# A change to a kernel

A Trainium2 kernel in raw Bass. Each change is traced through the code before it is run; then its result is given, and at the end why.

## The inputs

From the reference program:

~~~python
kernel_name = 'mk_gnn_preln_d2_gnn_r32_90ce99'
~~~

The reference program's inputs, by name, type and shape:

~~~text
x: float32 [3125, 128]
src: int32 [53125]
dst: int32 [53125]
edge_attr_64: float32 [53125, 64]
edge_weight: float32 [53125]
L0_gnn_W_lin: float32 [128, 128]
L0_gnn_b_lin: float32 [128]
L0_gnn_W_edge: float32 [64, 128]
L0_gnn_b_edge: float32 [128]
L1_gnn_W1: float32 [128, 128]
L1_gnn_b1: float32 [128]
L1_gnn_W2: float32 [128, 128]
L1_gnn_b2: float32 [128]
~~~

## The kernel

This version passes the check below. Parts that the changes do not touch are left out, as marked.

~~~python
from contextlib import ExitStack
import concourse.bass as bass
from concourse import mybir
F32 = mybir.dt.float32
BF16 = mybir.dt.bfloat16
I32 = mybir.dt.int32
ALU = mybir.AluOpType
ACT = mybir.ActivationFunctionType
P = 128
BANK = 512
def build_graph_layers(nc, x, src, dst, edge_attr, edge_weight, W_lin, b_lin, W_edge, b_edge,
                       W1, b1, W2, b2, out):
    N, D = x.shape
    E, DE = edge_attr.shape
    T = -(-N // P)
    NP = T * P
    NR = N - (T - 1) * P
    C = -(-E // P)
    ER = E - (C - 1) * P
    K = 4
    PL = C // K
    LROW = K * P
    LR = E - (PL - 1) * LROW
    DX = DE + 2
# ... lines 25 to 27 left out
    TC = T + 1
# ... lines 29 to 32 left out
    STG = 4
    NSTG = 4
    UNIT = STG * NSTG
    UNITS = C // UNIT
# ... lines 37 to 40 left out
    with ExitStack() as ctx:
        def sb(name, shape, dt=F32):
            return ctx.enter_context(nc.sbuf_tensor(name, shape, dt))
        def sem(name):
            return ctx.enter_context(nc.semaphore(name))
# ... lines 46 to 53 left out
        arena = sb("arena", [P, 4 * NP])
        rows = arena[:, :].rearrange("p (a m n) -> p a m n", a=2, m=2)
        wslot = arena[:, :].rearrange("p (k n) -> p k n", k=4)
        iota_n = arena[:, 0:NP]
        onehot = arena[:, NP:3 * NP].rearrange("p (k n) -> p k n", k=2)
# ... lines 59 to 64 stand in the diff
        metaP = sb("metaP", [P, 3, C])
        edge_acc = sb("edge_acc", [P, T, DX])
        last_row = sb("last_row", [P, NR])
        ohd = sb("ohd", [P, 4, P])
        ohs = sb("ohs", [P, 4, P])
# ... lines 70 to 72 left out
        iotaF = sb("iotaF", [P, P])
        iotaD = sb("iotaD", [P, P])
        pcol = sb("pcol", [P, 1])
        ident = sb("ident", [P, P])
        identB = sb("identB", [P, P], BF16)
        triB = sb("triB", [P, P], BF16)
        pick = sb("pick", [P, 2 * T - 1], BF16)
        spread = sb("spread", [T, T, P], BF16)
        zeros = sb("zeros", [P, BANK])
        ones_col = sb("ones_col", [P, 1])
        listI = sb("listI", [P, 2, LROW + 1], I32)
        listF = sb("listF", [P, 3, LROW])
        scratch = sb("scratch", [P, 9 * C])
        ti = scratch[:, 0:3 * C].bitcast(I32).rearrange("p (k c) -> p k c", k=3)
        tf = scratch[:, 3 * C:9 * C].rearrange("p (k c) -> p k c", k=6)
        parts = [scratch[:, q * (NP // 2):(q + 1) * (NP // 2)].bitcast(BF16) for q in range(2)]
        parts.append(sumT[:, 0:NP // 2].bitcast(BF16))
        shiB = sb("shiB", [P, C], BF16)
        dhiB = sb("dhiB", [P, C], BF16)
        cumB = sb("cumB", [T, C], BF16)
        before = sb("before", [P, C])
# ... lines 94 to 99 stand in the diff
        bufF = sb("bufF", [1, T])
        bufI = sb("bufI", [1, T], I32)
        unitF = sb("unitF", [1, T])
        unitI = sb("unitI", [1, T + 1], I32)
        flagI = sb("flagI", [1, 1], I32)
        slotF = sb("slotF", [P, 2, 3])
        slotI = sb("slotI", [P, 2, 1], I32)
# ... lines 107 to 126 left out
        acc = psum("acc", [P, 8 * BANK])
# ... lines 128 to 136 left out
        pos_ready = sem("pos_ready")
        meta_kept = sem("meta_kept")
        lists_taken = sem("lists_taken")
        edge_w_t = sem("edge_w_t")
        first_part = sem("first_part")
        rest_ready = sem("rest_ready")
        second_part = sem("second_part")
        ln_shift = sem("ln_shift")
# ... lines 145 to 151 stand in the diff
        hi_ready = sem("hi_ready")
        oh_src_ready = sem("oh_src_ready")
        oh_dst_ready = sem("oh_dst_ready")
        tot_done = sem("tot_done")
        cum_ready = sem("cum_ready")
        rank_done = sem("rank_done")
        rank_taken = sem("rank_taken")
# ... lines 159 to 178 left out
        stage_in = [sem(f"stage_in{k}") for k in range(NSTG)]
        scattered = [sem(f"scattered{k}") for k in range(NSTG)]
# ... lines 181 to 189 left out
        parts_ready = sem("parts_ready")
# ... lines 191 to 206 left out
        deg_safe = sem("deg_safe")
        deg_sqrt = sem("deg_sqrt")
        out_done = sem("out_done")
        dve_chain = sem("dve_chain")
        fast_chain = sem("fast_chain")
# ... lines 212 to 218 stand in the diff
        STORES = 4
        EDGE_ADDS = (4, 8, 12, 16, 20)
        FROM = 3
        ADD = 1
        PIECES = 6 * 2 * 3
        def pieces_at(j):
            twos = PIECES - (TC - FROM)
            first = max(0, j - FROM) + min(max(0, j - FROM), twos)
            return list(range(first, first + (1 if j - FROM >= twos else 2))) if j >= FROM else []
# ... lines 228 to 255 left out
        def _(sp):
            full = (PL - 1) * LROW
            def load_rows(to, a, done):
# ... lines 259 to 261 left out
                sp.dma_start(to[PL - 1:PL, 0:LR], a[full:E].rearrange("(p n) -> p n", p=1)).then_inc(done, 16)
# ... lines 263 to 278 left out
            sp.dma_start(b1s[:, :], b1.rearrange("(a d) -> a d", a=1).broadcast_to([P, D])).then_inc(weights_in, 16)
            sp.dma_start(b2s[:, :], b2.rearrange("(a d) -> a d", a=1).broadcast_to([P, D])).then_inc(weights_in, 16)
            def stage_edges(unit, k):
                row = unit * (UNIT * P) + k * (STG * P)
                sp.dma_start(stage[:, k, :, 0:DE],
                             edge_attr[bass.ds(row, STG * P), :].rearrange("(c p) f -> p c f", p=P)).then_inc(stage_in[k], 16)
            def stage_meta(unit, k):
                sp.dma_start(stage[:, k, :, DE:ROW],
                             metaX[:, bass.ds(unit * UNIT + k * STG, STG), :]).then_inc(stage_in[k], 16)
            for k in range(NSTG):
                stage_edges(0, k)
            sp.wait_ge(pos_ready, 1)
            for k in range(NSTG):
                stage_meta(0, k)
            for n in range(FIRST):
                for k in range(NSTG):
# ... lines 295 to 300 stand in the diff
                    if last:
                        at = (C - STG) * P
                        sp.dma_start(stage[:, k, 0:STG - 1, 0:DE],
                                     edge_attr[at:(C - 1) * P, :].rearrange("(c p) f -> p c f", p=P)).then_inc(stage_in[k], 16)
                        sp.dma_start(stage[0:ER, k, STG - 1, 0:DE], edge_attr[(C - 1) * P:E, :]).then_inc(stage_in[k], 16)
# ... lines 306 to 308 left out
                def refill(n, ks):
                    for k in ks:
                        sp.wait_ge(scattered[k], n * (16 * STG) + 16 * STG)
                        stage_load(n + 1, k)
                def next_units(first, end):
                    with sp.If(first < end):
                        with sp.Fori(first, end) as n:
                            refill(n, range(NSTG))
                def unit(t):
# ... lines 318 to 324 stand in the diff
                def tile_records(t, par):
                    first, end = unit(t), unit(t + 1)
                    with sp.If(first < end):
                        next_units(first, end - 1)
                        held = sp.value_load(heldI[0:1, bass.ds(t, 1)], min_val=1, max_val=NSTG)
                        for k in range(NSTG):
# ... lines 331 to 339 left out
                ends = [sp.value_load(tailI[0:1, q:q + 1], min_val=1, max_val=2 * NSTG) for q in range(2)]
                for n in range(2 * NSTG):
                    k = n % NSTG
                    sp.wait_ge(scattered[k], (UNITS - 1 + n // NSTG) * 16 * STG)
                    if n < NSTG:
                        stage_load(UNITS - 1, k, last=(k == NSTG - 1))
                    for q, end in enumerate(ends):
# ... lines 347 to 350 left out
                sp.wait_ge(sum_done, 1)
                for r in range(2):
                    def load_weights(q, c):
                        k = slot_of(r, c)
                        sp.wait_ge(w_used, q * 4 + (c + 1 + r * T))
# ... lines 356 to 362 stand in the diff
                with sp.Fori(0, HALF - 1) as i:
                    for k in range(2):
                        sp.wait_ge(chunk_done, 2 * i + k + 1)
                        sp.dma_start(erow[:, k, 0:DE], edge_attr[bass.ds(i * (2 * P) + k * P, P), :]).then_inc(erow_in[k], 16)
                sp.wait_ge(chunk_done, C - 1)
# ... lines 368 to 376 left out
            for g in range(NB):
                sp.wait_ge(rows_done, 2 * NB + g + 1)
                lo, hi = group(g)[0], group(g)[-1] + 1
                if hi == T:
                    sp.dma_start(out[(T - 1) * P:N, :], z_sb[0:NR, T - 1, :]).then_inc(out_done, 16)
                else:
                    sp.dma_start(out[lo * P:hi * P, :].rearrange("(t p) f -> p t f", p=P), z_sb[:, lo:hi, :]).then_inc(out_done, 16)
            sp.wait_ge(out_done, 16 * NB)
        @block.gpsimd
        def _(pool):
            tail = LEAD // 32 * 32
            pool.memset(listI[tail:P, 0, LR:LROW + 1], -1).then_inc(list_pads, 1)
            pool.memset(listI[tail:P, 1, LR:LROW + 1], N - 1).then_inc(list_pads, 1)
            pool.memset(listF[tail:P, 2, LR:LROW], 0.0).then_inc(list_pads, 1)
            pool.wait_ge(list_pads, 3)
            pool.iota(iotaF[:, :], [[1, P]], base=0, channel_multiplier=0,
                      allow_small_or_imprecise_dtypes=True).then_inc(pool_consts, 1)
            pool.iota(pcol[:, :], [[0, 1]], base=0, channel_multiplier=1,
                      allow_small_or_imprecise_dtypes=True).then_inc(pool_consts, 1)
            pool.memset(rec[:, 1, :, :], 0.0).then_inc(rec_zero, 1)
# ... lines 397 to 418 stand in the diff
                        for c in range(STG):
                            scatter(k, c)
                for k in range(NSTG):
                    pool.wait_ge(stage_in[k], UNITS * 32 + (16 if k == NSTG - 1 else 0))
                    for c in range(STG):
                        scatter(k, c, ER if k == NSTG - 1 and c == STG - 1 else P)
            with pool.Else():
# ... lines 426 to 428 left out
                for r in range(3):
                    pool.wait_ge(table_out, 16 * (r + 1))
                    with pool.Fori(0, HALF) as i:
                        for k in range(2):
                            pool.wait_ge(idx_ready, 2 * i + k + 1 + r * C)
                            pool.wait_ge(msg_ready, 2 * i + k + 1 + r * C)
                            pool.sem_inc(pool_turn, 1)
                            pool.indirect_dma_start(
                                out=gath[:, k, :], out_offset=None, in_=table[:, :],
# ... lines 438 to 454 stand in the diff
            act.wait_ge(ln_var, 1)
            act.activation(std[:, :], std[:, :], ACT.Sqrt).then_inc(ln_std, 1)
            act.wait_ge(ln_shift, 1)
            for t in range(T):
                ins = act.activation(z_sb[:, t, :], x_sb[:, t, :], ACT.Relu, bias=shift[:, t:t + 1], scale=rstd[:, t:t + 1])
            ins.then_inc(z_ready, 1)
            def copy_sums(r, dstT, n):
                for b, (lo, hi) in enumerate(banks):
                    act.wait_ge(sum_done, r * NB + b + 1)
                    act.activation(dstT[0:n, lo:hi], acc[0:n, lo:hi], ACT.Copy).then_inc(sum_copied, 1)
            fast = sorted_fits(act)
            with act.If(fast):
                def weigh(tt, u):
# ... lines 468 to 470 left out
                    act.wait_ge(ohd_ready, tt * (2 * TC) + u + 1)
                    act.activation(ohw[:, s, :], ohs[:, s, :], ACT.Copy,
                                   scale=rec[:, (u // TC) % 2, j, DE + 1:DE + 2]).then_inc(ohw_ready, 1)
                AHEAD = 2
                def take_last(t):
                    act.wait_ge(last_added, t)
                    act.activation(last_row[:, :], work[0][:, 3 * P:3 * P + NR], ACT.Copy).then_inc(last_taken, 1)
                def store_row(tt, par, q):
                    if q == 0:
                        act.wait_ge(row_ready, tt * 2 + (par + 1))
                    cols = slice(q * N // STORES, (q + 1) * N // STORES)
                    act.dma_start(wmat[bass.ds(tt * (2 * P) + par * P, P), cols], rows[:, par, 1, cols]).then_inc(w_out[par], 16)
                def tile(tt, par):
# ... lines 484 to 486 left out
                    for j in range(TC):
# ... lines 488 to 498 left out
                        act.wait_ge(built, tt * (2 * TC) + (u + 5))
                        if j == 4 and not first:
                            take_last(tt * 2 + par)
                        if j == TC - 1:
                            act.activation(second[:, par, 0:2 * P], work[j % 2][:, 0:2 * P], ACT.Copy).then_inc(rec_free, 1)
                            act.activation(second[:, par, 2 * P:2 * P + DX], work[j % 2][:, 2 * P:2 * P + DX],
                                           ACT.Copy).then_inc(evac, 1)
# ... lines 506 to 509 left out
                        act.activation(edge_row[:, par, j, :], work[j % 2][:, 2 * P:2 * P + DX], ACT.Copy).then_inc(evac, 1)
                rows_z = z_sb[:, :, :].rearrange("p t f -> p (t f)")
                act.wait_ge(z_ready, 1)
                for q in range(PIECE):
                    at = slice(q * NP // PIECE, (q + 1) * NP // PIECE)
                    act.activation(parts[0][:, at], rows_z[:, at], ACT.Copy).then_inc(first_part, 1)
                for q in range(PIECE):
                    at = slice(q * NP // PIECE, (q + 1) * NP // PIECE)
                    act.wait_ge(rest_ready, q + 1)
                    act.activation(parts[1][:, at], rows_z[:, at], ACT.Copy).then_inc(second_part, 1)
                act.sem_inc(rec_free, 2)
# ... lines 521 to 528 left out
                for g, (lo, hi) in enumerate(banks):
                    if g < NB - 1:
                        act.activation(sumT[:, lo:hi], acc[:, lo:hi], ACT.Copy).then_inc(sum_copied, 1)
                    act.wait_ge(edge_t, g + 1)
                    act.activation(edgeT[0:DX, lo:hi], work[g % 2][0:DX, 0:hi - lo], ACT.Copy).then_inc(sum_copied, 1)
                    if g == 1:
                        act.wait_ge(w_out[0], 16 * STORES * (T // 2 + 1))
                        act.sem_inc(w_stored, 1)
                act.wait_ge(sum_copied, 2 * NB - 1)
                act.sem_inc(sum_copied, 1)
# ... lines 539 to 564 left out
        def _(pe):
            def turn_list(f):
                for k in range(K):
                    mm = pe.transpose(acc[:, (4 + f) * BANK + k * PL:(4 + f) * BANK + (k + 1) * PL],
                                      listF[0:PL, f, k * P:(k + 1) * P], ident[0:PL, 0:PL])
                return mm
            pe.wait_ge(ident_set, 1)
            pe.wait_ge(lists_f, 2)
            turn_list(0)
            turn_list(1).then_inc(lists_t, 1)
# ... lines 575 to 601 stand in the diff
            pe.wait_ge(pairs_copied, 1)
            for g in range(G):
                mm = pe.matmul(acc[0:T, 4 * BANK:4 * BANK + T], ident[0:G * T, g * T:(g + 1) * T],
                               cnt[0:G * T, g * T:(g + 1) * T], start=(g == 0), stop=(g == G - 1))
            mm.then_inc(count_done, 1)
            pe.wait_ge(rowsum_ready, 1)
            pe.matmul(acc[0:1, 6 * BANK:6 * BANK + T], rowsum[:, :], upto[:, :], start=True,
                      stop=True).then_inc(cum_done, 1)
            pe.wait_ge(bad_ready, 1)
            pe.matmul(acc[0:1, 6 * BANK + 64:6 * BANK + 65], bad[:, 2:3], ones_col[:, :], start=True, stop=True).then_inc(bad_done, 1)
            def clear_sums(n, bs):
                for lo, hi in bs:
                    pe.matmul(acc[0:n, lo:hi], zeros[:, 0:n], zeros[:, 0:hi - lo], start=True, stop=False,
                              skip_group_check=True)
            def chunk_sums(r):
                n = DX if r == 0 else P
                clear_sums(n, banks)
                with pe.Fori(0, HALF) as i:
                    for k in range(2):
# ... lines 621 to 628 left out
                        for lo, hi in banks:
                            mm = pe.matmul(acc[0:n, lo:hi], lhs, onehot[:, k, lo:hi], start=False, stop=False,
                                           skip_group_check=True)
                        mm.then_inc(chunk_done, 1)
                if r >= 2:
                    for t in range(T):
                        mm = pe.matmul(acc[:, t * P:(t + 1) * P], z_sb[:, t, :], ident[:, :], start=False,
                                       stop=False, skip_group_check=True)
                else:
                    mm = pe.matmul(acc[0:n, NP - P:NP], zeros[:, 0:n], zeros[:, 0:P], start=False, stop=False,
                                   skip_group_check=True)
                mm.then_inc(sum_done, 1)
                pe.wait_ge(sum_done, r * NB + 1)
                pe.sem_inc(sum_done, NB - 1)
            def project(r, g):
                for t in group(g):
                    cols = slice(t * P, (t + 1) * P)
                    mm = pe.matmul(acc[:, cols], sumT[:, cols], (wl, w1, w2)[r][:, :], start=True, stop=(r > 0))
                    if r == 0:
                        mm = pe.matmul(acc[:, cols], edgeT[0:DX, cols], we[0:DX, :], start=False, stop=True)
                mm.then_inc(proj_done, 1)
            fast = sorted_fits(pe)
            with pe.If(fast):
# ... lines 652 to 658 stand in the diff
                    lo = n // 3 * (BANK // 2)
                    hi = lo + BANK // 2
                    return pe.matmul(acc[:, lo:hi], parts[n % 3][:, bass.ds(t * P, P)], upper_half(rows[:, par, 0, lo:hi]),
                                     start=False, stop=False, skip_group_check=True)
                def sum_row_last(t, par):
                    for q in range(3):
                        mm = pe.matmul(work[0][:, 3 * P:3 * P + NR], parts[q][:, bass.ds(t * P, P)],
                                       upper_half(rows[:, par, 0, 6 * BANK:N]), start=(q == 0), stop=(q == 2),
                                       skip_group_check=True)
                    return mm
                def chunk(tt, par, j):
                    u = par * TC + j
                    s, b = u % 4, work[j % 2]
                    if j in WEIGHED:
                        pe.wait_ge(ohd_ready, tt * (2 * TC) + (u + 1))
                    else:
                        pe.wait_ge(ohw_ready, tt * (2 * BY_ACT) + (par * BY_ACT + j + 1 - sum(w < j for w in WEIGHED)))
# ... lines 676 to 681 stand in the diff
                            mm.then_inc(row_summed, 1)
                    if not isinstance(tt, int) or tt * 2 * TC + u >= 2:
                        pe.wait_ge(evac, tt * (2 * TC) + (u - 1))
                    if j == 4 and not (isinstance(tt, int) and tt == 0 and par == 0):
                        sum_row_last(tt * 2 + (par - 1), 1 - par)
                    n = nodes_of(j)
                    pe.matmul(b[:, 0:n], upper_half(ohd[:, s, :]), upper_half(ohs[:, s, 0:n]), start=True, stop=True,
                              skip_group_check=True)
                    for piece in pieces[1:]:
                        sum_row(tt * 2 + (par - 1), 1 - par, piece)
                    pe.matmul(b[:, P:P + n], ohd[:, s, :], ohw[:, s, 0:n], start=True, stop=(j < TC - 1),
                              skip_group_check=True)
                    if j == TC - 1:
                        pe.matmul(b[:, P:2 * P], identB[:, :], identB[:, :], start=False, stop=True, skip_group_check=True)
                    pe.matmul(b[:, 2 * P:2 * P + DX], ohs[:, s, :], rec[:, par, j, 0:DX], start=True, stop=True,
                              skip_group_check=True).then_inc(built, 1)
# ... lines 698 to 703 left out
                pe.wait_ge(evac, T * TC)
                sum_row_last(T - 1, 0).then_inc(row_summed, 1)
                pe.wait_ge(row_summed, T + 2)
                pe.sem_inc(sum_done, 2 * NB)
                pe.sem_inc(w_used, 4)
                pe.wait_ge(weights_in, 16 * 8)
                pe.wait_ge(bias_sum, 1)
                def turn_edges(g):
                    if g >= 2:
                        pe.wait_ge(sum_copied, 2 * g - 2)
                    for t in group(g):
                        mm = pe.transpose(work[g % 2][0:DX, (t % 4) * P:(t % 4 + 1) * P], edge_acc[:, t, :], ident[:, :])
                    mm.then_inc(edge_t, 1)
# ... lines 717 to 724 left out
            with pe.Else():
# ... lines 726 to 729 left out
                for t in range(T):
                    mm = pe.matmul(acc[:, 7 * BANK + t:7 * BANK + t + 1], edgeT[0:DX, t * P:(t + 1) * P], sel[0:DX, :],
                                   start=True, stop=True)
                mm.then_inc(deg_done, 1)
# ... lines 734 to 737 left out
            for r in range(1, 3):
                with pe.If(fast):
                    def weigh_tile(q, c):
# ... lines 741 to 744 left out
                        for b, (lo, hi) in enumerate(banks):
                            hi = min(hi, N)
# ... lines 747 to 749 left out
                            mm = pe.matmul(acc[:, lo:hi], hslot[:, k, :], wslot[:, k, lo:hi], start=first,
                                           stop=False, skip_group_check=True)
                            if isinstance(q, int) and t == T - 1:
                                mm.then_inc(sum_done, 1)
                        if not (isinstance(q, int) and t == T - 1):
                            mm.then_inc(w_used, 1)
                        else:
                            pe.wait_ge(sum_done, (r + 2) * NB)
                            pe.sem_inc(w_used, 1)
# ... lines 759 to 767 left out
        def _(dve):
            def chained(done):
                count = [0]
                def link(ins):
                    count[0] += 1
                    ins.then_inc(done, 1)
                    dve.wait_ge(done, count[0])
                return link
            link, link_fast, link_general = chained(dve_chain), chained(fast_chain), chained(general_chain)
            def wide(col):
                return col.unsqueeze(2).broadcast_to([P, T, D])
            def variances():
                dve.tensor_scalar(std[:, :], mv[:, :, 1], EPS, None, ALU.add).then_inc(ln_var, 1)
            dve.wait_ge(pool_consts, 2)
            dve.tensor_scalar(ident[:, :], iotaF[:, :], pcol[:, :], None, ALU.is_equal).then_inc(ident_set, 1)
            dve.tensor_scalar(identB[:, :], iotaF[:, :], pcol[:, :], None, ALU.is_equal)
            dve.tensor_scalar(triB[:, :], iotaF[:, :], pcol[:, :], None, ALU.is_gt)
            dve.tensor_scalar(pick[:, :], iotaF[:, 0:2 * T - 1], float(T - 1), None, ALU.is_equal)
# ... lines 786 to 866 stand in the diff
            for t in range(T):
                last = dve.bn_stats(stats[:, t, :], x_sb[:, t, :])
            link(last)
            for t in range(T):
                last = dve.bn_aggr(mv[:, t, :], stats[:, t, :])
            link(last)
# ... lines 873 to 875 left out
            dve.scalar_tensor_tensor(out=shift[:, :], in0=mv[:, :, 0], scalar=-1.0, in1=rstd[:, :],
                                     op0=ALU.mult, op1=ALU.mult).then_inc(ln_shift, 1)
            dve.wait_ge(pairs_done, 1)
            dve.tensor_copy(cnt[0:G * T, :], acc[0:G * T, 5 * BANK:5 * BANK + G * T]).then_inc(pairs_copied, 1)
            dve.wait_ge(count_done, 1)
            dve.tensor_reduce(rowsum[:, :], acc[0:T, 4 * BANK:4 * BANK + T], mybir.AxisListType.X, ALU.add).then_inc(rowsum_ready, 1)
            link(dve.scalar_tensor_tensor(out=cnt[0:T, 0:T], in0=ident[0:T, 0:T], scalar=-float(P),
                                          in1=acc[0:T, 4 * BANK:4 * BANK + T], op0=ALU.mult, op1=ALU.add))
            link(dve.tensor_reduce(bad[0:T, 1:2], cnt[0:T, 0:T], mybir.AxisListType.X, ALU.max))
            link(dve.tensor_scalar(bad[0:T, 1:2], bad[0:T, 1:2], -float(P), 0.0, ALU.add, ALU.max))
            link(dve.tensor_tensor(bad[:, 2:3], bad[:, 0:1], bad[:, 1:2], ALU.add))
# ... lines 887 to 893 stand in the diff
            dve.tensor_scalar(unitI[:, 1:T + 1], unitI[:, 1:T + 1], (UNIT * P).bit_length() - 1, None, ALU.arith_shift_right)
            link(dve.tensor_scalar(bufI[:, :], bufI[:, :], (STG * P).bit_length() - 1, None, ALU.arith_shift_right))
            dve.tensor_scalar(tailI[:, :], bufI[:, T - 3:T - 1], -(UNITS - 2) * NSTG, 1, ALU.add, ALU.max)
            link(dve.scalar_tensor_tensor(out=heldI[:, :], in0=unitI[:, 1:T + 1], scalar=-float(NSTG), in1=bufI[:, :],
                                          op0=ALU.mult, op1=ALU.add))
            dve.tensor_scalar(heldI[:, :], heldI[:, :], NSTG, 1, ALU.add, ALU.max)
            link(dve.tensor_scalar(unitF[:, 0:1], unitI[:, T - 3:T - 2], float(UNITS - 2), None, ALU.is_gt))
            link(dve.tensor_tensor(bad[0:1, 2:3], bad[0:1, 2:3], unitF[:, 0:1], ALU.add))
            dve.tensor_tensor(bad[:, 2:3], bad[:, 2:3], bad[:, 3:4], ALU.add).then_inc(bad_ready, 1)
            dve.wait_ge(bad_done, 1)
            dve.tensor_scalar(flagI[:, :], acc[0:1, 6 * BANK + 64:6 * BANK + 65], 0.0, None, ALU.is_equal).then_inc(flag_ready, 1)
            dve.wait_ge(weights_in, 16 * 8)
            dve.tensor_tensor(we[DE:DE + 1, :], we[DE:DE + 1, :], be[DE:DE + 1, :], ALU.add).then_inc(bias_sum, 1)
            def take_slots(n, i, k):
                dve.tensor_copy(slotF[:, k, :], metaP[:, :, bass.ds(2 * i + k, 1)].rearrange("p f a -> p (f a)")).then_inc(ew_ready, 1)
            def one_hot(k):
                dve.tensor_scalar(onehot[:, k, :], iota_n, slotF[:, k, 0:1], None, ALU.is_equal).then_inc(oh_ready, 1)
            def weigh_rows(r):
                with dve.Fori(0, HALF) as i:
                    for k in range(2):
# ... lines 914 to 916 left out
                        dve.tensor_copy(slotI[:, k, :], metaP[:, 1, bass.ds(2 * i + k, 1)]).then_inc(idx_ready, 1)
                        dve.wait_ge(ew_ready, n + (r + 1) * C)
                        one_hot(k)
                        dve.wait_ge(gath_in[k], i * 16 + 16 + r * HALF * 16)
                        dve.tensor_scalar(msg[:, k, :], gath[:, k, :], ones_col[:, :] if r == 0 else slotF[:, k, 2:3],
# ... lines 922 to 927 stand in the diff
                for q in range(PIECE):
                    at = slice(q * NP // PIECE, (q + 1) * NP // PIECE)
                    dve.wait_ge(first_part, q + 1)
                    dve.tensor_tensor(rowsF[:, at], rowsF[:, at], parts[0][:, at], ALU.subtract).then_inc(rest_ready, 1)
                for q in range(PIECE):
                    at = slice(q * NP // PIECE, (q + 1) * NP // PIECE)
                    dve.wait_ge(second_part, q + 1)
                    last = dve.tensor_tensor(parts[2][:, at], rowsF[:, at], parts[1][:, at], ALU.subtract)
                last.then_inc(parts_ready, 1)
                dve.sem_inc(edge_added, 2)
                dve.sem_inc(last_added, 1)
                def one_hots(tt, u):
                    par, j, s = (u // TC) % 2, u % TC, u % 4
                    r = rec[:, par, j, :]
                    if j == 0:
                        dve.wait_ge(rec_in[par], tt * 16 + (16 + 16 * (u // (2 * TC))))
                    dve.wait_ge(built, tt * (2 * TC) + (u + 1))
# ... lines 945 to 964 left out
                def add_second(t, par):
                    dve.wait_ge(evac, t * TC + TC)
                    at = rows[:, par, :, bass.ds(t * P, P)]
                    dve.tensor_tensor(at, at, second[:, par, 0:2 * P].rearrange("p (m n) -> p m n", m=2),
                                      ALU.add).then_inc(row_ready, 1)
                    at = edge_acc[:, bass.ds(t, 1), :].rearrange("p a f -> p (a f)")
                    dve.wait_ge(edge_added, t + 2)
                    dve.tensor_tensor(at, at, second[:, par, 2 * P:2 * P + DX], ALU.add).then_inc(second_added, 1)
# ... lines 973 to 1008 left out
            def proj(g):
                lo, hi = banks[g]
# ... lines 1011 to 1013 left out
            for g in range(NB + 1):
# ... lines 1015 to 1018 left out
                if g:
                    dve.wait_ge(rows_done, g)
                    for t in group(g - 1):
                        last = dve.bn_stats(stats[:, t, :], x_sb[:, t, :])
# ... lines 1023 to 1028 left out
            for t in group(NB - 1):
                last = dve.bn_aggr(mv[:, t, :], stats[:, t, :])
# ... lines 1031 to 1046 left out
            def scale_back(r, g):
                dve.wait_ge(proj_done, r * NB + g + 1)
                for t in group(g):
                    last = dve.scalar_tensor_tensor(out=z_sb[:, t, :], in0=acc[:, t * P:(t + 1) * P], scalar=dinv[:, t:t + 1],
# ... lines 1051 to 1079 left out
~~~

## The check

Each version is built for the chip and then run in the instruction-level simulator with its race detector on. The run must end, and the outputs must be finite and agree with the reference within bounds. A version can fail by a data race, a semaphore race, a deadlock, NaN or inf, wrong values, a read of memory that it has not written, or a refusal by the build. The simulator fills memory that was never written with NaN and refuses most reads of bytes that still belong to an earlier tile.

## Change 1, to the kernel above

~~~diff
--- before.py
+++ after.py
@@ -59,6 +59,7 @@
         arena_b = arena[:, :].bitcast(BF16)
         oh_src = arena_b[:, 0:T * C].rearrange("p (j c) -> p j c", j=T)
         oh_dst = arena_b[:, T * C:2 * T * C]
+        dst_by_chunk = oh_dst.rearrange("p (c t) -> p c t", t=T)
         rec = sb("rec", [P, 2, TC, REC])
         stage = sb("stage", [P, NSTG, STG, ROW])
         metaX = sb("metaX", [P, C, MX])
@@ -94,6 +95,9 @@
         bad = sb("bad", [P, 4])
         cnt = sb("cnt", [P, 5 * T])
         rowsum = sb("rowsum", [T, 1])
+        carry = sb("carry", [T, 1])
+        far = sb("far", [P, 1])
+        iotaB = sb("iotaB", [P, T], BF16)
         upto = sb("upto", [T, T])
         heldI = sb("heldI", [1, T], I32)
         tailI = sb("tailI", [1, 2], I32)
@@ -145,7 +149,9 @@
         ident_set = sem("ident_set")
         pool_consts = sem("pool_consts")
         consts = sem("consts")
-        zeros_out = sem("zeros_out")
+        spread_set = sem("spread_set")
+        zeros_first = sem("zeros_first")
+        zeros_rest = sem("zeros_rest")
         bias_sum = sem("bias_sum")
         lists_f = sem("lists_f")
         lists_t = sem("lists_t")
@@ -212,7 +218,13 @@
         general_chain = sem("general_chain")
         pool_turn = sem("pool_turn")
         HALF = C // 2
-        FIRST = 1
+        FIRST = 3
+        EARLY = (FIRST + 1) * UNIT
+        PARTS = ((0, EARLY), (EARLY, C))
+        ZFIRST = 8
+        G = 5
+        PAIRS = [(c, min(C, c + 20 * G)) for c in range(0, C - 20, 20 * G)]
+        PAIRS[-1] = (PAIRS[-1][0], C)
         PIECE = 5
         WEIGHED = range(2, TC, 3)
         BY_ACT = TC - len(WEIGHED)
@@ -295,6 +307,7 @@
                     sp.wait_ge(scattered[k], (n + 1) * 16 * STG)
                     stage_edges(n + 1, k)
                     stage_meta(n + 1, k)
+            sp.wait_ge(pos_ready, 2)
             fast = sorted_fits(sp)
             with sp.If(fast):
                 def stage_load(unit, k, last=False):
@@ -318,7 +331,8 @@
                     return sp.value_load(unitI[0:1, bass.ds(t, 1)], min_val=0, max_val=UNITS - 2)
                 def load_records(t, par):
                     if par:
-                        sp.wait_ge(zeros_out, 16 * T)
+                        sp.wait_ge(zeros_first, 16 * ZFIRST)
+                        sp.wait_ge(zeros_rest, 16 * (T - ZFIRST))
                     sp.wait_ge(rec_free, t + 1)
                     at = records[bass.ds(t * (P * TC), P * TC), :].rearrange("(p j) r -> p j r", p=P)
                     sp.dma_start(rec[:, par, :, :], at).then_inc(rec_in[par], 16)
@@ -356,7 +370,8 @@
                         sp.dma_start(wslot[:, k, 0:N], wmat[bass.ds(q * (4 * P) + c * P, P), :]).then_inc(w_in[k], 16)
                     weight_tiles(sp, load_weights)
             with sp.Else():
-                sp.wait_ge(zeros_out, 16 * T)
+                sp.wait_ge(zeros_first, 16 * ZFIRST)
+                sp.wait_ge(zeros_rest, 16 * (T - ZFIRST))
                 for k in range(NSTG):
                     sp.wait_ge(stage_in[k], 32 * (FIRST + 1))
                 sp.wait_ge(gen_consts, 2)
@@ -397,22 +412,22 @@
             pool.memset(x_sb[:, T - 1, :], 0.0).then_inc(pads_set, 1)
             pool.memset(we[:, :], 0.0).then_inc(pads_set, 1)
             pool.memset(ones_col[:, :], 1.0).then_inc(pool_consts, 1)
-            pool.memset(zeros[:, :], 0.0).then_inc(pool_consts, 1)
             pool.memset(metaX[:, :, 0], 1.0).then_inc(pool_consts, 1)
-            pool.memset(edge_acc[:, :, :], 0.0).then_inc(pool_consts, 1)
             def scatter(k, c, n=P):
                 pool.indirect_dma_start(
                     out=records[:, :], out_offset=bass.IndirectOffsetOnAxis(
                         ap=stage[0:n, k, c, REC:ROW].bitcast(I32), axis=0),
                     in_=stage[0:n, k, c, 0:REC], in_offset=None).then_inc(scattered[k], 16)
-            pool.wait_ge(zeros_out, 16 * T)
-            for k in range(NSTG):
-                pool.wait_ge(stage_in[k], 32)
-                for c in range(STG):
-                    scatter(k, c)
+            pool.wait_ge(zeros_first, 16 * ZFIRST)
+            for n in range(FIRST):
+                for k in range(NSTG):
+                    pool.wait_ge(stage_in[k], n * 32 + 32)
+                    for c in range(STG):
+                        scatter(k, c)
             fast = sorted_fits(pool)
             with pool.If(fast):
-                with pool.Fori(1, UNITS - 1) as n:
+                pool.wait_ge(zeros_rest, 16 * (T - ZFIRST))
+                with pool.Fori(FIRST, UNITS - 1) as n:
                     for k in range(NSTG):
                         pool.wait_ge(stage_in[k], n * 32 + 32)
                         pool.sem_inc(pool_turn, 1)
@@ -438,17 +453,19 @@
                                 in_offset=bass.IndirectOffsetOnAxis(ap=slotI[:, k, :], axis=0)).then_inc(gath_in[k], 16)
         @block.scalar
         def _(act):
+            act.wait_ge(ident_set, 1)
+            act.activation(spread[:, :, :], ident[0:T, 0:T].unsqueeze(2).broadcast_to([T, T, P]), ACT.Copy).then_inc(spread_set, 1)
             act.wait_ge(rec_zero, 1)
             for t in range(T):
                 act.dma_start(records[t * P * TC:(t + 1) * P * TC, :].rearrange("(p j) r -> p j r", p=P),
-                              rec[:, 1, :, :]).then_inc(zeros_out, 16)
+                              rec[:, 1, :, :]).then_inc(zeros_first if t < ZFIRST else zeros_rest, 16)
             def keep_list(f):
                 act.activation(metaP[:, f, :].rearrange("p (l k) -> p l k", k=K),
                                acc[:, (4 + f) * BANK:(4 + f) * BANK + K * PL].rearrange("p (k l) -> p l k", k=K), ACT.Copy)
-            act.wait_ge(lists_taken, 1)
+            act.wait_ge(lists_taken, 3)
             for f in range(2):
                 keep_list(f)
-            act.wait_ge(lists_taken, 2)
+            act.wait_ge(lists_taken, 4)
             act.activation(metaP[:, 2, :].rearrange("p (l k) -> p l k", k=K),
                            acc[:, 6 * BANK:6 * BANK + K * PL].rearrange("p (k l) -> p l k", k=K),
                            ACT.Copy).then_inc(meta_kept, 1)
@@ -575,27 +592,28 @@
             pe.wait_ge(edge_w_in, 16 * 3)
             turn_list(2).then_inc(edge_w_t, 1)
             pe.wait_ge(consts, 1)
-            pe.wait_ge(pool_consts, 6)
-            tot = acc[0:T, 7 * BANK:7 * BANK + C]
-            for j in range(T):
-                pe.wait_ge(oh_src_ready, j + 1)
-                mm = pe.matmul(tot, pick[:, T - 1 - j:2 * T - 1 - j], oh_src[:, j, :], start=(j == 0), stop=(j == T - 1))
-            mm.then_inc(tot_done, 1)
-            pe.wait_ge(cum_ready, 1)
-            for j in range(T):
-                if j >= 4:
-                    pe.wait_ge(rank_taken, j - 3)
-                o = acc[:, (j % 4) * BANK:(j % 4) * BANK + C]
-                pe.matmul(o, triB[:, :], oh_src[:, j, :], start=True, stop=False)
-                pe.matmul(o, spread[:, j, :], cumB[:, :], start=False, stop=True).then_inc(rank_done, 1)
-            G = 5
+            pe.wait_ge(spread_set, 1)
+            for q, (lo, hi) in enumerate(PARTS):
+                tot = acc[0:T, 7 * BANK + lo:7 * BANK + hi]
+                for j in range(T):
+                    pe.wait_ge(oh_src_ready, q * T + j + 1)
+                    mm = pe.matmul(tot, pick[:, T - 1 - j:2 * T - 1 - j], oh_src[:, j, lo:hi], start=(j == 0), stop=(j == T - 1))
+                mm.then_inc(tot_done, 1)
+                pe.wait_ge(cum_ready, q + 1)
+                for j in range(T):
+                    if q * T + j >= 4:
+                        pe.wait_ge(rank_taken, q * T + j - 3)
+                    o = acc[:, (j % 4) * BANK:(j % 4) * BANK + hi - lo]
+                    pe.matmul(o, triB[:, :], oh_src[:, j, lo:hi], start=True, stop=False)
+                    pe.matmul(o, spread[:, j, :], cumB[:, lo:hi], start=False, stop=True).then_inc(rank_done, 1)
             pairs = acc[0:G * T, 5 * BANK:5 * BANK + G * T].rearrange("p (c j) -> p c j", c=G)
             src_by_chunk = oh_src.rearrange("p j c -> p c j")
-            pe.wait_ge(oh_dst_ready, 1)
             pe.wait_ge(meta_kept, 1)
-            for q in range(C // G):
-                pe.matmul(pairs, oh_dst[:, q * G * T:(q + 1) * G * T], src_by_chunk[:, q * G:(q + 1) * G, :],
-                          start=(q == 0), stop=False, skip_group_check=True)
+            for n, (lo, hi) in enumerate(PAIRS):
+                pe.wait_ge(oh_dst_ready, n + 1)
+                for c in range(lo, hi - G + 1, G):
+                    pe.matmul(pairs, oh_dst[:, c * T:(c + G) * T], src_by_chunk[:, c:c + G, :],
+                              start=(c == 0), stop=False, skip_group_check=True)
             mm = pe.matmul(pairs[0:T, 0, :], oh_dst[:, (C - 1) * T:C * T], src_by_chunk[:, C - 1, :],
                            start=False, stop=True, skip_group_check=True)
             mm.then_inc(pairs_done, 1)
@@ -652,7 +670,6 @@
                 pe.sem_inc(built, 4)
                 pe.sem_inc(row_summed, 2)
                 clear_sums(P, banks[:6])
-                pe.wait_ge(parts_ready, 1)
                 def sum_row(t, par, n):
                     if n == 0:
                         pe.wait_ge(row_ready, t + 1)
@@ -676,6 +693,8 @@
                     pieces = []
                     if not (isinstance(tt, int) and tt == 0 and par == 0):
                         pieces = pieces_at(j)
+                    if isinstance(tt, int) and tt == 0 and par == 1 and j == FROM:
+                        pe.wait_ge(parts_ready, 1)
                     for n in pieces[:1]:
                         mm = sum_row(tt * 2 + (par - 1), 1 - par, n)
                         if n == PIECES - 1:
@@ -786,81 +805,88 @@
             dve.tensor_scalar(upto[:, :], iotaF[0:T, 0:T], pcol[0:T, :], None, ALU.is_ge)
             dve.tensor_scalar(sel[:, :], pcol[:, :], float(DE + 1), None, ALU.is_equal)
             dve.tensor_scalar(iotaD[:, :], iotaF[:, :], 1.0, None, ALU.add)
+            dve.tensor_copy(iotaB[:, :], iotaF[:, 0:T])
+            dve.memset(zeros[:, :], 0.0)
+            dve.memset(carry[:, :], 0.0).then_inc(consts, 1)
             dve.wait_ge(lists_in, 16 * 6)
             for f in range(2):
                 dve.tensor_copy(listF[0:PL, f, :], listI[0:PL, f, 0:LROW]).then_inc(lists_f, 1)
-            dve.tensor_scalar(spread[:, :, :], iotaF[0:T, 0:T].unsqueeze(2).broadcast_to([T, T, P]), pcol[0:T, :], None,
-                              ALU.is_equal).then_inc(consts, 1)
-            dve.wait_ge(lists_t, 1)
             S_HI, D_HI, WR, POS, S_LO, D_LO = range(6)
-            for f in range(2):
-                last = dve.tensor_copy(ti[:, f, :].rearrange("p (l k) -> p l k", k=K),
-                                       acc[:, (4 + f) * BANK:(4 + f) * BANK + K * PL].rearrange("p (k l) -> p l k", k=K))
-            link(last)
-            dve.sem_inc(lists_taken, 1)
-            dve.tensor_scalar(ti[:, 2, :], ti[:, 0, :], 7, None, ALU.arith_shift_right)
-            link(dve.tensor_scalar(listI[:, 0, 0:C], ti[:, 1, :], 7, None, ALU.arith_shift_right))
-            dve.tensor_copy(shiB[:, :], ti[:, 2, :])
-            dve.tensor_copy(dhiB[:, :], listI[:, 0, 0:C])
-            dve.tensor_copy(tf[:, S_HI, :], ti[:, 2, :]).then_inc(hi_ready, 1)
-            dve.tensor_copy(tf[:, D_HI, :], listI[:, 0, 0:C]).then_inc(hi_ready, 1)
-            dve.wait_ge(hi_ready, 2)
-            for j in range(T):
-                dve.tensor_scalar(oh_src[:, j, :], shiB[:, :], float(j), None, ALU.is_equal).then_inc(oh_src_ready, 1)
-            dve.wait_ge(pool_consts, 6)
-            dve.tensor_scalar(ti[:, 0, :], ti[:, 0, :], P - 1, None, ALU.bitwise_and)
-            dve.tensor_scalar(ti[:, 1, :], ti[:, 1, :], P - 1, None, ALU.bitwise_and)
-            dve.tensor_tensor(tf[:, D_LO, :], tf[:, S_HI, :], tf[:, D_HI, :], ALU.is_equal)
-            dve.tensor_scalar(tf[:, WR, :], tf[:, S_HI, :], -1.0 / P, T / P, ALU.mult, ALU.add)
-            link(dve.scalar_tensor_tensor(out=tf[:, S_HI, :], in0=tf[:, D_HI, :], scalar=float(P * TC), in1=tf[:, S_HI, :],
-                                          op0=ALU.mult, op1=ALU.add))
-            dve.tensor_tensor(tf[:, D_LO, :], tf[:, D_LO, :], tf[:, WR, :], ALU.mult)
-            dve.tensor_scalar(metaX[:, :, 3], ti[:, 1, :], 1.0, None, ALU.add)
-            dve.tensor_copy(metaX[:, :, 2], ti[:, 0, :])
-            dve.wait_ge(edge_w_t, 1)
-            link(dve.tensor_copy(metaX[:, :, 1].rearrange("p (l k) -> p l k", k=K),
-                                 acc[:, 6 * BANK:6 * BANK + K * PL].rearrange("p (k l) -> p l k", k=K)))
-            dve.sem_inc(lists_taken, 1)
-            earlier = [before[:, :], tf[:, S_LO, :]]
-            for e in earlier:
-                last = dve.memset(e, 0.0)
-            link(last)
-            tot = acc[0:T, 7 * BANK:7 * BANK + C]
-            dve.wait_ge(tot_done, 1)
-            link(dve.tensor_copy(tf[0:T, POS, :], tot))
-            link(dve.tensor_tensor_scan(tf[0:T, WR, :], ones_col[0:T, :].broadcast_to([T, C]),
-                                        tf[0:T, POS, :], 0.0, ALU.mult, ALU.add))
-            link(dve.tensor_tensor(tf[0:T, WR, :], tf[0:T, WR, :], tf[0:T, POS, :], ALU.subtract))
-            link(dve.tensor_copy(ti[0:T, 2, :], tf[0:T, WR, :]))
-            link(dve.tensor_scalar(ti[0:T, 2, :], ti[0:T, 2, :], 255, None, ALU.bitwise_and))
-            dve.tensor_copy(cumB[:, :], ti[0:T, 2, :]).then_inc(cum_ready, 1)
-            for j in range(T):
-                dve.wait_ge(rank_done, j + 1)
-                if j >= 2:
-                    dve.wait_ge(rank_taken, j - 1)
-                last = dve.copy_predicated(earlier[j % 2], oh_src[:, j, :].bitcast(mybir.dt.uint16),
-                                           acc[:, (j % 4) * BANK:(j % 4) * BANK + C])
-                last.then_inc(rank_taken, 1)
-            dve.wait_ge(rank_taken, T)
-            link(dve.tensor_tensor(before[:, :], before[:, :], tf[:, S_LO, :], ALU.add))
-            link(dve.tensor_copy(ti[:, 2, :], before[:, :]))
-            dve.tensor_scalar(listI[:, 0, 0:C], ti[:, 2, :], P - 1, None, ALU.bitwise_and)
-            link(dve.tensor_scalar(listI[:, 1, 0:C], ti[:, 2, :], P, None, ALU.bitwise_and))
-            dve.tensor_copy(tf[:, WR, :], listI[:, 0, 0:C])
-            link(dve.tensor_copy(tf[:, POS, :], listI[:, 1, 0:C]))
-            link(dve.scalar_tensor_tensor(out=tf[:, S_HI, :], in0=tf[:, WR, :], scalar=float(TC), in1=tf[:, S_HI, :],
-                                          op0=ALU.mult, op1=ALU.add))
-            link(dve.tensor_tensor(tf[:, POS, :], tf[:, POS, :], tf[:, D_LO, :], ALU.mult))
-            link(dve.tensor_tensor(tf[:, POS, :], tf[:, POS, :], tf[:, S_HI, :], ALU.add))
-            dve.tensor_copy(metaX[:, :, 4].bitcast(I32), tf[:, POS, :]).then_inc(pos_ready, 1)
-            dst_by_chunk = oh_dst.rearrange("p (c t) -> p c t", t=T)
-            for j in range(T):
-                last = dve.tensor_scalar(dst_by_chunk[:, :, j], dhiB[:, :], float(j), None, ALU.is_equal)
-            last.then_inc(oh_dst_ready, 1)
-            G = 5
+            earlier = [before, tf[:, S_LO, :]]
+            def listed(f, lo, hi):
+                return acc[:, (4 + f) * BANK:(4 + f) * BANK + K * PL].rearrange("p (k l) -> p l k", k=K)[:, lo // K:hi // K, :]
+            def by_list(a):
+                return a.rearrange("p (l k) -> p l k", k=K)
+            def record_rows(q, lo, hi):
+                at = slice(lo, hi)
+                tot = acc[0:T, 7 * BANK + lo:7 * BANK + hi]
+                if q == 0:
+                    dve.wait_ge(pool_consts, 4)
+                    dve.wait_ge(lists_t, 1)
+                link(dve.tensor_copy(by_list(ti[:, 0, at]), listed(0, lo, hi)))
+                link(dve.tensor_scalar(ti[:, 2, at], ti[:, 0, at], 7, None, ALU.arith_shift_right))
+                link(dve.tensor_copy(shiB[:, at], ti[:, 2, at]))
+                for j in range(T):
+                    dve.tensor_scalar(oh_src[:, j, at], shiB[:, at], float(j), None, ALU.is_equal).then_inc(oh_src_ready, 1)
+                dve.tensor_copy(tf[:, S_HI, at], ti[:, 2, at])
+                link(dve.tensor_copy(by_list(ti[:, 1, at]), listed(1, lo, hi)))
+                dve.sem_inc(lists_taken, 1)
+                dve.tensor_scalar(ti[:, 0, at], ti[:, 0, at], P - 1, None, ALU.bitwise_and)
+                link(dve.tensor_scalar(listI[:, 0, at], ti[:, 1, at], 7, None, ALU.arith_shift_right))
+                dve.tensor_scalar(ti[:, 1, at], ti[:, 1, at], P - 1, None, ALU.bitwise_and)
+                dve.tensor_copy(dhiB[:, at], listI[:, 0, at])
+                last = dve.tensor_copy(tf[:, D_HI, at], listI[:, 0, at])
+                for e in earlier:
+                    dve.memset(e[:, at], 0.0)
+                dve.wait_ge(tot_done, q + 1)
+                link(dve.tensor_copy(tf[0:T, POS, at], tot))
+                link(dve.tensor_tensor_scan(tf[0:T, WR, at], ones_col[0:T, :].broadcast_to([T, hi - lo]),
+                                            tf[0:T, POS, at], 0.0, ALU.mult, ALU.add))
+                link(dve.scalar_tensor_tensor(out=tf[0:T, POS, at], in0=tf[0:T, WR, at], scalar=carry[:, :],
+                                              in1=tf[0:T, POS, at], op0=ALU.add, op1=ALU.subtract))
+                link(dve.tensor_copy(ti[0:T, 2, at], tf[0:T, POS, at]))
+                link(dve.tensor_scalar(ti[0:T, 2, at], ti[0:T, 2, at], 255, None, ALU.bitwise_and))
+                dve.tensor_copy(cumB[:, at], ti[0:T, 2, at]).then_inc(cum_ready, 1)
+                link(dve.tensor_scalar(carry[:, :], tf[0:T, WR, hi - 1:hi], carry[:, :], None, ALU.add))
+                dve.tensor_tensor(tf[:, D_LO, at], tf[:, S_HI, at], tf[:, D_HI, at], ALU.is_equal)
+                dve.tensor_scalar(tf[:, WR, at], tf[:, S_HI, at], -1.0 / P, T / P, ALU.mult, ALU.add)
+                link(dve.scalar_tensor_tensor(out=tf[:, S_HI, at], in0=tf[:, D_HI, at], scalar=float(P * TC),
+                                              in1=tf[:, S_HI, at], op0=ALU.mult, op1=ALU.add))
+                link(dve.tensor_tensor(tf[:, D_LO, at], tf[:, D_LO, at], tf[:, WR, at], ALU.mult))
+                dve.tensor_scalar(metaX[:, at, 3], ti[:, 1, at], 1.0, None, ALU.add)
+                dve.tensor_copy(metaX[:, at, 2], ti[:, 0, at])
+                dve.wait_ge(edge_w_t, 1)
+                link(dve.tensor_copy(by_list(metaX[:, at, 1]), listed(2, lo, hi)))
+                dve.sem_inc(lists_taken, 1)
+                for j in range(T):
+                    dve.wait_ge(rank_done, q * T + j + 1)
+                    if j >= 2:
+                        dve.wait_ge(rank_taken, q * T + j - 1)
+                    dve.copy_predicated(earlier[j % 2][:, at], oh_src[:, j, at].bitcast(mybir.dt.uint16),
+                                        acc[:, (j % 4) * BANK:(j % 4) * BANK + hi - lo]).then_inc(rank_taken, 1)
+                dve.wait_ge(rank_taken, (q + 1) * T)
+                link(dve.tensor_tensor(before[:, at], before[:, at], tf[:, S_LO, at], ALU.add))
+                link(dve.tensor_copy(ti[:, 2, at], before[:, at]))
+                dve.tensor_scalar(listI[:, 0, at], ti[:, 2, at], P - 1, None, ALU.bitwise_and)
+                link(dve.tensor_scalar(listI[:, 1, at], ti[:, 2, at], P, None, ALU.bitwise_and))
+                dve.tensor_copy(tf[:, WR, at], listI[:, 0, at])
+                link(dve.tensor_copy(tf[:, POS, at], listI[:, 1, at]))
+                link(dve.scalar_tensor_tensor(out=tf[:, S_HI, at], in0=tf[:, WR, at], scalar=float(TC),
+                                              in1=tf[:, S_HI, at], op0=ALU.mult, op1=ALU.add))
+                link(dve.tensor_tensor(tf[:, POS, at], tf[:, POS, at], tf[:, D_LO, at], ALU.mult))
+                link(dve.tensor_tensor(tf[:, POS, at], tf[:, POS, at], tf[:, S_HI, at], ALU.add))
+                dve.tensor_copy(metaX[:, at, 4].bitcast(I32), tf[:, POS, at]).then_inc(pos_ready, 1)
+            for q, (lo, hi) in enumerate(PARTS):
+                record_rows(q, lo, hi)
+            for lo, hi in PAIRS:
+                dve.tensor_tensor(dst_by_chunk[:, lo:hi, :], dhiB[:, lo:hi].unsqueeze(2).broadcast_to([P, hi - lo, T]),
+                                  iotaB[:, :].unsqueeze(1).broadcast_to([P, hi - lo, T]), ALU.is_equal).then_inc(oh_dst_ready, 1)
             link(dve.memset(bad[:, :], 0.0))
             link(dve.tensor_tensor(listF[0:PL, 0, 0:LROW - 1], listF[0:PL, 1, 0:LROW - 1], listF[0:PL, 1, 1:LROW], ALU.is_gt))
             link(dve.tensor_reduce(bad[0:PL, 0:1], listF[0:PL, 0, 0:LROW - 1], mybir.AxisListType.X, ALU.add))
+            link(dve.tensor_reduce(far[:, :], dhiB[:, 0:FIRST * UNIT], mybir.AxisListType.X, ALU.max))
+            link(dve.scalar_tensor_tensor(out=bad[:, 0:1], in0=far[:, :], scalar=float(ZFIRST), in1=bad[:, 0:1],
+                                          op0=ALU.is_ge, op1=ALU.add))
             dve.wait_ge(next_in, 16)
             link(dve.tensor_tensor(bad[0:PL - 1, 3:4], listF[0:PL - 1, 1, LROW - 1:LROW], listI[0:PL - 1, 1, LROW:LROW + 1], ALU.is_gt))
             dve.wait_ge(x_in, 32)
@@ -887,7 +913,7 @@
             dve.wait_ge(cum_done, 1)
             ends = acc[0:1, 6 * BANK:6 * BANK + T]
             link(dve.memset(unitI[:, :], FIRST))
-            dve.tensor_scalar(unitF[:, :], ends, float(UNIT * P - 1), float((FIRST + 2) * UNIT * P - 1), ALU.add, ALU.max)
+            dve.tensor_scalar(unitF[:, :], ends, float(UNIT * P - 1), float((FIRST + 1) * UNIT * P - 1), ALU.add, ALU.max)
             link(dve.tensor_scalar(bufF[:, :], ends, float(STG * P - 1), None, ALU.add))
             dve.tensor_copy(unitI[:, 1:T + 1], unitF[:, :])
             link(dve.tensor_copy(bufI[:, :], bufF[:, :]))
@@ -922,6 +948,7 @@
                                           None, ALU.mult).then_inc(msg_ready, 1)
             fast = sorted_fits(dve)
             with dve.If(fast):
+                dve.memset(edge_acc[:, :, :], 0.0)
                 dve.memset(sumT[:, 6 * BANK:NP], 0.0)
                 dve.memset(wslot[:, :, N:NP], 0.0)
                 rowsF = z_sb[:, :, :].rearrange("p t f -> p (t f)")
~~~

### Trace

1. Hunks in order.
- `dst_by_chunk`: a view of `oh_dst`, moved up.
- New SBUF tensors `carry` [T,1], `far` [P,1], `iotaB` [P,T] bf16.
- `zeros_out` is split into `zeros_first` and `zeros_rest`; `spread_set` is new.
- `FIRST` goes 1 to 3; `EARLY`=64; new `PARTS`, `ZFIRST`=8, `PAIRS`, shared `G`.
- SP: `pos_ready` 2 before the flag; split zero waits.
- Pool: three memsets become one; the scatter is unrolled over three units.
- ACT: writes `spread`, splits the zero stores, waits `lists_taken` 3 and 4.
- PE: tot and rank run per part, pairs per `PAIRS`; `parts_ready` moves into the chunk.
- DVE: `record_rows` per part, broadcast one-hots, the `far` test, the `unitF` clamp, `edge_acc` memset in the fast branch.

2. Sizes. `sum_row_last` takes columns `6 * BANK:N` into NR columns, so T=25 and NP=3200. The old loop of `C // G` groups plus chunk C-1 needs C = 5m+1, and UNIT=16 divides C. `parts` needs 9C >= 3200 and `arena` needs C <= 512, so C is 416 or 496. The new tensors add about 58 bytes per partition. That is small and the total cannot be formed.

3. Does `PAIRS` cover each chunk once? For C=416, range(0,396,100) gives 0,100,200,300, and the last becomes (300,416). In (0,100), c runs 0..95. In (300,416), range(300,412,5) ends at 410 and covers 414. Chunk 415 is the separate matmul. For C=496 the last range(400,492,5) ends at 490 and covers 494, then 495 follows. PE waits `oh_dst_ready` n+1, one increment per pair. The coverage is exact.

4. Constants. Pool now gives `pool_consts` 2 iotas + `ones_col` + `metaX` = 4, and DVE waits 4. PE no longer waits on it. PE needs `zeros`, `pick`, `triB`, all DVE writes before the `carry` memset that increments `consts`. `ones_col` on PE comes after `bad_ready`, which follows DVE's wait for 4. `spread[p,j,:] = ident[p,j]` holds the same 0/1 as before; ACT waits `ident_set`, PE waits `spread_set`. Whether an unprinted line waits for 6 cannot be seen.

5. DVE dependencies in part 0. `ti[:,0]`, `ti[:,2]` and `shiB` are each linked. The one-hots and `tf S_HI` read linked data. `ti[:,1]` is linked before its shift, and `listI[:,0]` is linked before `dhiB` and `D_HI` read it. `D_HI` is next read at `D_LO`, several links later. `ti[0:T,2]` is overwritten after `S_HI` was copied and linked. The listI columns overwritten are 0..C-1, below the LROW column read later. No unlinked adjacent read-after-write appears.

6. Is the prefix right across parts? `POS = (WR + carry) - POS` is the exclusive count plus the carry. Then `carry = WR[hi-1] + carry`, linked, after the read of the old carry. Part 1 starts at column 64 with the total of columns 0..63. `cumB` keeps & 255, exact in bf16.

7. Rank banks at the seam. PE at q=1, j=0 writes bank 0 after `rank_taken` 22, yet bank 0 was last used by q=0, j=24, which is taken only at 25. Is that a collision? PE first waited `oh_src_ready` 26 for the part 1 tot. DVE issues that one-hot after `dve.wait_ge(rank_taken, (q + 1) * T)` = 25, so the seam is ordered. For j=4, wait 26 covers q=1 j=0. DVE at j=2 waits 26, the previous write to the same `earlier` buffer. The tot write into bank 7 in part 1 is likewise after DVE's read of part 0.

8. List banks. `lists_taken` goes 1 (ti, q0), 2 (weights, q0), 3 (ti, q1), 4. ACT reads banks 4 and 5 at 3, when DVE has finished with the lists in both and next reads 7 and 6. ACT reads bank 6 at 4. PE's pairs in bank 5 wait `meta_kept`. The rule of the PSUM page in the Trainium skill, that two engines must not touch one bank and quadrant together, is kept.

9. Early staging. After `pos_ready` 1, SP stages units 0..3, chunks 0..63, exactly the columns of part 0. DVE meanwhile writes columns from 64 of `metaX`, so they are disjoint. `oh_src[:, j, 64:]` and `cumB[:, 64:]` are disjoint from PE's reads too. Pool unit n waits `stage_in` 32, 64, 96. SP waits `scattered` 64, 128, 192 before units 1, 2, 3. The fast loop starts at n=3 with `stage_in` 128, already issued; refill(3) waits 256. There is no cycle, since Pool's early scatters need nothing of part 1.

10. Can early scatters meet zeroing? Rows are dhi*P*TC plus an offset within the tile, so tiles 0..7 are zeroed under `zeros_first` 128. The first 48 chunks hold 6144 edges. C=416 means about 2100 edges per tile, so an even spread reaches tile 2 or 3. `far >= 8` sets `bad` otherwise. Later scatters wait `zeros_rest` 16*17. SP's first par 0 load is ordered through `scattered`; par 1 overwrites `rec[:,1]` only after both zero semaphores. Could the detector treat a scatter as writing all of `records`? The passing code already reads tile t while later units scatter, so rows are distinguished.

11. The clamp. (3+1)*2048-1 = 8191, shifted by 11 gives 3, the initial `unitI`. Then tile 0 has first == end == 3 and skips the If body. Are its records complete? SP waited 192 on every slot, so units 0..2 have landed. What happens on first == end is in unprinted lines 331 to 339. The same case was already possible for any later pair of tiles in one unit. `heldI` for tile 0 clips to 1, in range.

12. General branch: `stage_in` 32*(FIRST+1) = 128 equals units 0..3.

13. `parts_ready`. The first pieces are at tt=0, par=1, j=3; `sum_row_last` comes at j=4. If that chunk were not an int-tt one, would it race? DVE's `one_hots` come after the `parts` writes in its program, and the PE chunk needs `ohd_ready` or `ohw_ready`, so the order holds either way.

14. `edge_acc` memset is now unlinked. Its adds wait `evac`, which follows `built` and `ohd_ready`, later DVE completions than the memset. PE's transposes follow the adds. `far` and the compare are linked, and `is_ge` gives the 0/1 wanted, which is then added to `bad`. The broadcast `tensor_tensor` has SBUF inputs starting at partition 0, as the VectorE page advises.

15. Weighing. No printed line yields a fault. The riskiest new access is the rank matmul into bank 0 at the part seam, closed by `dve.wait_ge(rank_taken, (q + 1) * T)` ahead of the part 1 `oh_src_ready`. Next is the scatter beside the zero stores, closed by the `zeros_first` wait while the early rows lie in tiles 0..7. Residual doubt lies in unprinted waits and the first == end path. The forecast is a pass.

Verdict before the run: it passes the check (chance of passing: 83 in 100).

### Result

The version passed the check. It also gave the right result on a Trainium2 chip.

## Why change 1 passed

A near version failed with a data race:

~~~text
RaceCondition: Single-core race (core 0)
READ(ones_col) without proper synchronization with prior op WRITE(ones_col) which is Pool instruction #14, but this READ is only synchronized with Pool instructions through #10.
Prior Instruction I-1109 :  PL Memset out=[dt.float32@ones_col_set:[[1, 128], [1, 1]]] mode=Const constant=1065353216  update:S[pool_consts]++1
[cut]
~~~

From that version to this one:

~~~diff
--- before.py
+++ after.py
@@ -822,4 +822,5 @@
                 tot = acc[0:T, 7 * BANK + lo:7 * BANK + hi]
                 if q == 0:
+                    dve.wait_ge(pool_consts, 4)
                     dve.wait_ge(lists_t, 1)
                 link(dve.tensor_copy(by_list(ti[:, 0, at]), listed(0, lo, hi)))
@@ -875,6 +876,4 @@
                 link(dve.tensor_tensor(tf[:, POS, at], tf[:, POS, at], tf[:, D_LO, at], ALU.mult))
                 link(dve.tensor_tensor(tf[:, POS, at], tf[:, POS, at], tf[:, S_HI, at], ALU.add))
-                if q == 0:
-                    dve.wait_ge(pool_consts, 4)
                 dve.tensor_copy(metaX[:, at, 4].bitcast(I32), tf[:, POS, at]).then_inc(pos_ready, 1)
             for q, (lo, hi) in enumerate(PARTS):
~~~

The easiest place to break is `record_rows` at q = 0. Its `tensor_tensor_scan` reads `ones_col[0:T, :]` on DVE, while Pool writes `ones_col` by memset. The start of the DVE block waits only for `pool_consts` 2, which the two iotas meet. Pool's remaining increments come from the `ones_col` and `metaX[:, :, 0]` memsets, so 4 is the full count. `dve.wait_ge(pool_consts, 4)` before `lists_t` therefore orders the memset before the scan.

The near version had that wait only just before the `pos_ready` copy, long after the scan. That still covered `metaX[:, :, 0]` for SP's metadata loads, but not `ones_col`. Its message names the Pool write of `ones_col`, instruction #14, and a reader synchronized only through #10. The reader is not named. The part 0 scan is the likely one, being the printed DVE read of `ones_col` that the moved wait newly covers.

The rule comes from the message and from the Trainium skill's overview: engines run independently and only a semaphore orders them. The old kernel protected the scan with `dve.wait_ge(pool_consts, 6)`, placed before it.

The trace in hindsight. The forecast was right, but the trace did not name the risk that the near version exposed. Step 4 counted `pool_consts` to 4 and covered `ones_col` on PE. It never matched DVE's wait to the scan's read of `ones_col`.

Step 1 is false: "three memsets become one". Four memsets incrementing `pool_consts` stand in that hunk and two remain, `ones_col` and `metaX[:, :, 0]`.

The other numbers recount correctly, the seam waits 22, 25 and 26 and the clamp 8191 among them. Steps 4 and 11 rested partly on left-out lines. The pass settles their doubts for the tested inputs: no hidden wait for 6 hung, and a first tile with first == end did no harm. It also settles step 10's doubt about scatters beside the zero stores.

To carry over. When memsets leave a counted semaphore and its wait is lowered or moved, list every buffer that count covers and find each engine's first read or later write of it, scan and broadcast operands included. The wait must stand before the earliest of those reads and writes that no other wait already covers.
